# A change to a kernel

A Trainium2 kernel in Tile for eight cores. Each change is traced through the code before it is run; then its result is given, and at the end why.

## The inputs

From the reference program:

~~~python
kernel_name = 'mk_seq_postln_d1_jaxref_r8_f2b1ae'
~~~

The reference program's inputs, by name, type and shape, before any split over the cores:

~~~text
L0_attn_hidden_states: bfloat16 [2, 512, 512]
L0_attn_w_in: bfloat16 [1284, 512]
L0_attn_conv_w: bfloat16 [768, 4]
L0_attn_conv_b: bfloat16 [768]
L0_attn_A_log: bfloat16 [4]
L0_attn_D: bfloat16 [4]
L0_attn_dt_bias: bfloat16 [4]
L0_attn_w_out: bfloat16 [512, 512]
L0_attn_ln1_w: bfloat16 [512]
L0_attn_ln2_w: bfloat16 [512]
L0_attn_gate_w: bfloat16 [1792, 512]
L0_attn_up_w: bfloat16 [1792, 512]
L0_attn_down_w: bfloat16 [512, 1792]
L0_ffn_w_gate: bfloat16 [1376, 512]
L0_ffn_w_up: bfloat16 [1376, 512]
L0_ffn_w_down: bfloat16 [512, 1376]
~~~

## The kernel

This version passes the check below.

~~~python
import contextlib
import concourse.bass as bass
from concourse import mybir
ALL = ("core_a", "core_b", "hbm")
BF = mybir.dt.bfloat16
F32 = mybir.dt.float32
ACTF = mybir.ActivationFunctionType
OP = mybir.AluOpType
EPS = 1e-5
def input_shard_spec():
    return {
        "L0_attn_hidden_states": ("core_a", None, None),
        "L0_attn_A_log": (("core_b", "hbm"),),
        "L0_attn_D": (("core_b", "hbm"),),
        "L0_attn_dt_bias": (("core_b", "hbm"),),
        "L0_attn_w_out": (ALL, None),
        "L0_attn_gate_w": (ALL, None),
        "L0_attn_up_w": (ALL, None),
        "L0_attn_down_w": (ALL, None),
        "L0_ffn_w_gate": (ALL, None),
        "L0_ffn_w_up": (ALL, None),
        "L0_ffn_w_down": (ALL, None),
    }
def kernel(tc, ins, outs):
    with contextlib.ExitStack() as es:
        _body(es, tc, ins, outs)
def _body(es, tc, ins, outs):
    nc = tc.nc
    V, S, G, PE, SP = nc.vector, nc.scalar, nc.gpsimd, nc.tensor, nc.sync
    es.enter_context(nc.allow_non_contiguous_dma(reason="small parameter vectors"))
    pool = es.enter_context(tc.sbuf_pool(name="sb", bufs=1))
    psT = es.enter_context(tc.psum_pool(name="psT", bufs=2))
    psM = es.enter_context(tc.psum_pool(name="psM", bufs=6))
    es.enter_context(tc.manual_schedule())
    shared = dict(w_nat="q", fq="q", x_scaled="i", inter="i", gu_nat="s", sil="s", x_nat="g", gs="g", Am="a", fg="a", dg="f", finter="f", xo2="v", v2="v")
    def sb(shape, dtype, name):
        return pool.tile(shape, dtype, name=name, tag=shared.get(name, name))
    def trp():
        return psT.tile([128, 1024], BF, name="T", tag="T")
    def mmp():
        return psM.tile([128, 512], F32, name="mm", tag="mm")
    hid = ins["L0_attn_hidden_states"]
    w_in = ins["L0_attn_w_in"]
    wo_d = sb([128, 8, 256], BF, "wo_d")
    wa_d = sb([128, 8, 896], BF, "wa_d")
    wb_d = sb([128, 8, 896], BF, "wb_d")
    wd2 = sb([128, 8, 14 * 64], BF, "wd2")
    wd3 = sb([128, 8, 16 * 88], BF, "wd3")
    wd4 = sb([128, 8, 11 * 64], BF, "wd4")
    yr = sb([128, 8, 128], BF, "yr")
    fsr = sb([128, 8, 4], F32, "fsr")
    fin = sb([128, 8, 512], BF, "fin")
    xn_ = sb([128, 4, 512], BF, "x_nat")
    xr = hid[0, :, :].rearrange("(c p) d -> p c d", p=128)
    wn = sb([128, 4, 512], BF, "w_nat")
    SP.dma_start(out=xn_[:, 0:2, :], in_=xr[:, 0:2, :])
    S.dma_start(out=xn_[:, 2:4, :], in_=xr[:, 2:4, :])
    SP.dma_start(out=wn[:, 0:2, :], in_=w_in[512:768, :].rearrange("(j p) d -> p j d", p=128))
    h_s = SP.partition_id() % 4
    SP.dma_start(out=wn[:, 2, :], in_=w_in[bass.ds(h_s * 128 + 768, 128), :])
    SP.dma_start(out=wn[:, 3, :], in_=w_in[bass.ds(h_s * 128, 128), :])
    cw = sb([128, 3, 4], BF, "cw")
    cb = sb([128, 3], BF, "cb")
    SP.dma_start(out=cw[:, 0:2, :], in_=ins["L0_attn_conv_w"][0:256, :].rearrange("(j p) t -> p j t", p=128))
    SP.dma_start(out=cw[:, 2, :], in_=ins["L0_attn_conv_w"][bass.ds(h_s * 128 + 256, 128), :])
    gun = sb([112, 4, 512], BF, "gu_nat")
    S.preload_act_table_set("natural_log_exp_and_others")
    S.dma_start(out=gun[:, 0:2, :], in_=ins["L0_attn_gate_w"].rearrange("(j p) d -> p j d", p=112))
    SP.dma_start(out=gun[:, 2:4, :], in_=ins["L0_attn_up_w"].rearrange("(j p) d -> p j d", p=112))
    SP.dma_start(out=cb[:, 0:2], in_=ins["L0_attn_conv_b"][0:256].rearrange("(j p) -> p j", p=128))
    SP.dma_start(out=cb[:, 2:3], in_=ins["L0_attn_conv_b"][bass.ds(h_s * 128 + 256, 128)].unsqueeze(1))
    won = sb([64, 512], BF, "wo_nat")
    SP.dma_start(out=won[:], in_=ins["L0_attn_w_out"][:, :])
    x_own = sb([128, 512], BF, "x_own")
    SP.dma_start(out=x_own[:], in_=hid[0, bass.ds(h_s * 128, 128), :])
    fgn = sb([86, 4, 512], BF, "fg_nat")
    SP.dma_start(out=fgn[:, 0:2, :], in_=ins["L0_ffn_w_gate"].rearrange("(j p) d -> p j d", p=86))
    SP.dma_start(out=fgn[:, 2:4, :], in_=ins["L0_ffn_w_up"].rearrange("(j p) d -> p j d", p=86))
    fdn = sb([64, 1376], BF, "fd_nat")
    SP.dma_start(out=fdn[:], in_=ins["L0_ffn_w_down"][:, :])
    dn = sb([64, 1792], BF, "d_nat")
    SP.dma_start(out=dn[:], in_=ins["L0_attn_down_w"][:, :])
    idt = sb([128, 128], BF, "idt")
    ones = sb([128, 512], BF, "ones")
    V.memset(idt[:], 0.0)
    G.affine_select(out=idt[:], in_=idt[:], compare_op=OP.not_equal, fill=1.0, base=0, pattern=[[-1, 128]], channel_multiplier=1)
    V.memset(ones[:], 1.0)
    neg = sb([128, 128], BF, "neg")
    V.memset(neg[:], 0.0)
    wdt = sb([128, 4], BF, "wdt")
    G.dma_start(out=wdt[:], in_=w_in[bass.ds(G.partition_id() % 4 + 1280, 1), :].rearrange("o (k p) -> p (o k)", p=128))
    ln1 = sb([128, 4], BF, "ln1")
    G.dma_start(out=ln1[:], in_=ins["L0_attn_ln1_w"].rearrange("(k p) -> p k", p=128))
    hp = sb([128, 3], BF, "hp")
    for i, n in enumerate(["L0_attn_A_log", "L0_attn_D", "L0_attn_dt_bias"]):
        G.dma_start(out=hp[:, i : i + 1], in_=ins[n][:].unsqueeze(0).to_broadcast([128, 1]))
    ln2 = sb([128, 4], BF, "ln2")
    G.dma_start(out=ln2[:], in_=ins["L0_attn_ln2_w"].rearrange("(k p) -> p k", p=128))
    trim = sb([128, 512], BF, "trim")
    G.affine_select(out=trim[:], in_=ones[:], compare_op=OP.is_ge, fill=0.0, base=0, pattern=[[1, 512]], channel_multiplier=-1)
    strict = sb([128, 128], BF, "strict")
    G.affine_select(out=strict[:], in_=ones[:, 0:128], compare_op=OP.is_gt, fill=0.0, base=0, pattern=[[-1, 128]], channel_multiplier=1)
    G.affine_select(out=neg[:], in_=neg[:], compare_op=OP.is_ge, fill=-30000.0, base=0, pattern=[[1, 128]], channel_multiplier=-1)
    onef = sb([128, 128], F32, "onef")
    V.memset(onef[:], 1.0)
    ysrc = sb([128, 8, 128], BF, "ysrc")
    V.memset(ysrc[:], 0.0)
    fsum = sb([128, 4], F32, "fsum")
    V.memset(fsum[:], 0.0)
    epsc = sb([128, 1], F32, "epsc")
    V.memset(epsc[:], EPS)
    mhalf = sb([128, 128], F32, "mhalf")
    V.memset(mhalf[:], -0.5)
    pre = sb([128, 3, 515], BF, "pre")
    V.memset(pre[:, :, 0:3], 0.0)
    src3 = sb([128, 16, 88], BF, "src3")
    V.memset(src3[:, 12:16, :], 0.0)
    fdq = sb([64, 11, 8, 16], BF, "fdq")
    V.memset(fdq[:, 10, :, :], 192.0)
    cc = es.enter_context(
        tc.collective(
            replica_groups=[list(range(8))],
            shared_outs=[wo_d[:], wa_d[:], wb_d[:], wd2[:], wd3[:], wd4[:], yr[:], fsr[:], fin[:]],
            sems=9,
        )
    )
    def bcast(dst, src, slot, pat="R p f -> S p R f", **kw):
        mode = kw or dict(repeat=pat)
        inc = cc.remote_dma_broadcast_einops(dst, src, remote_sem=cc.sems[slot], **mode)
        cc.wait_inc(cc.sems[slot], inc, acquire=[dst])
    def flat(t):
        return t[:].rearrange("p m s -> p (m s)")
    def warm(n):
        p = mmp()
        for _ in range(n):
            PE.matmul(p[:], ones[:, 0:128], ones[:], start=True, stop=True)
    warm(6)
    ss1 = sb([128, 4], F32, "ss1")
    rs1 = sb([128, 4], F32, "rs1")
    junk = sb([128, 512], BF, "junk")
    junk2 = sb([128, 512], BF, "junk2")
    xT = sb([128, 4, 512], BF, "xT")
    xs_ = sb([128, 4, 512], BF, "x_scaled")
    wT = sb([128, 4, 4, 128], BF, "wT")
    ln1f = sb([128, 4], F32, "ln1f")
    ln2f = sb([128, 4], F32, "ln2f")
    def wtrans(jj):
        t = trp()
        for j in range(2):
            for k in range(4):
                o = (k * 2 + j) * 128
                PE.transpose(t[:, o : o + 128], wn[:, 2 * jj + j, k * 128 : k * 128 + 128], idt[:])
        return t
    def xtrans(cp):
        t = trp()
        for c in range(2):
            for k in range(4):
                o = (k * 2 + c) * 128
                PE.transpose(t[:, o : o + 128], xs_[:, 2 * cp + c, k * 128 : k * 128 + 128], idt[:])
        return t
    def xstat(cp):
        c = 2 * cp
        S.activation(junk[:], xn_[:, c, :], ACTF.Square, accum_out=ss1[:, c : c + 1])
        V.tensor_tensor_reduce(junk2[:], xn_[:, c + 1, :], xn_[:, c + 1, :], 1.0, 0.0, OP.mult, OP.add, ss1[:, c + 1 : c + 2])
        S.activation(rs1[:, c : c + 2], ss1[:, c : c + 2], ACTF.Ln, bias=epsc[:], scale=1.0 / 512)
        S.activation(rs1[:, c : c + 2], rs1[:, c : c + 2], ACTF.Exp, scale=-0.5)
    def xscale(cp):
        for c in (2 * cp, 2 * cp + 1):
            V.tensor_scalar(xs_[:, c, :], xn_[:, c, :], rs1[:, c : c + 1], None, OP.mult)
    xstat(0)
    xscale(0)
    xstat(1)
    V.tensor_copy(ln1f[:], ln1[:])
    xscale(1)
    t0 = xtrans(0)
    t1 = wtrans(0)
    V.tensor_copy(xT[:, :, 0:256], t0[:].rearrange("p (k r) -> p k r", k=4))
    for k in range(4):
        S.activation(wT[:, k, 0:2, :], t1[:, k * 256 : k * 256 + 256].rearrange("p (j r) -> p j r", j=2), ACTF.Copy, scale=ln1f[:, k : k + 1])
    t2 = xtrans(1)
    V.tensor_copy(xT[:, :, 256:512], t2[:].rearrange("p (k r) -> p k r", k=4))
    t3 = wtrans(1)
    for k in range(4):
        S.activation(wT[:, k, 2:4, :], t3[:, k * 256 : k * 256 + 256].rearrange("p (j r) -> p j r", j=2), ACTF.Copy, scale=ln1f[:, k : k + 1])
    hpf = sb([128, 3], F32, "hpf")
    cwf = sb([128, 3, 4], F32, "cwf")
    cbf = sb([128, 3], F32, "cbf")
    wdl = sb([128, 4], BF, "wdl")
    V.tensor_tensor(wdl[:], wdt[:], ln1[:], OP.mult)
    V.tensor_copy(hpf[:], hp[:])
    V.tensor_copy(cwf[:], cw[:])
    V.tensor_copy(cbf[:], cb[:])
    V.tensor_copy(ln2f[:], ln2[:])
    dg = sb([128, 13, 128], BF, "dg")
    for b in (1, 2, 0):
        for tp in range(4):
            (G if b == 0 else V).tensor_scalar(dg[:, b * 4 + tp, :], idt[:], cwf[:, b, tp : tp + 1], None, OP.mult)
    G.tensor_scalar(dg[:, 12, :], idt[:], hpf[:, 1:2], None, OP.mult)
    eA = sb([128, 1], F32, "eA")
    S.activation(eA[:], hpf[:, 0:1], ACTF.Exp)
    dtp = mmp()
    for c in range(4):
        for k in range(4):
            PE.matmul(dtp[:, c : c + 1], xT[:, k, c * 128 : c * 128 + 128], wdl[:, k : k + 1], start=k == 0, stop=k == 3)
    au = sb([128, 4], F32, "au")
    dt = sb([128, 4], F32, "dt")
    ru = sb([128, 4], F32, "ru")
    S.activation(au[:], dtp[:, 0:4], ACTF.Abs, bias=hpf[:, 2:3])
    V.tensor_scalar(ru[:], dtp[:, 0:4], hpf[:, 2:3], 0.0, OP.add, OP.max)
    S.activation(au[:], au[:], ACTF.Exp, scale=-1.0)
    S.activation(au[:], au[:], ACTF.Ln, bias=1.0)
    V.tensor_tensor(dt[:], au[:], ru[:], OP.add)
    aa = sb([128, 4], F32, "aa")
    V.tensor_scalar(aa[:], dt[:], eA[:], -1.0, OP.mult, OP.mult)
    Am = sb([128, 4, 512], BF, "Am")
    act = sb([128, 3, 512], BF, "act")
    zs = sb([128, 512], BF, "zs")
    def proj(b):
        p = mmp()
        for k in range(4):
            PE.matmul(p[:], wT[:, k, b, :], xT[:, k, :], start=k == 0, stop=k == 3)
        return p
    def gutrans(half):
        t = trp()
        for k in range(4):
            for g in range(2):
                o = (k * 2 + g) * 112
                PE.transpose(t[:, o : o + 112], gun[:, 2 * g + half, k * 128 : k * 128 + 128], idt[0:112, 0:112])
        return t
    def conv(b):
        p = mmp()
        for tp in range(4):
            PE.matmul(p[:], dg[:, b * 4 + tp, :], pre[:, b, tp : tp + 512], start=tp == 0, stop=tp == 3)
        return p
    srcA = sb([128, 16, 56], BF, "srcA")
    srcB = sb([128, 16, 56], BF, "srcB")
    srcO = sb([128, 64, 4], BF, "srcO")
    pb = proj(1)
    V.tensor_copy(pre[:, 1, 3:515], pb[:])
    S.preload_act_table_set("silu_and_others")
    pc = proj(2)
    for c in range(4):
        V.tensor_scalar(Am[:, c, 0 : 512 - 128 * c], trim[:, 0 : 512 - 128 * c], aa[:, c : c + 1], None, OP.mult)
    V.tensor_copy(pre[:, 2, 3:515], pc[:])
    tA = gutrans(0)
    for k in range(4):
        S.activation(
            srcA[:, :, k * 14 : k * 14 + 14].rearrange("p m s -> p s m"),
            tA[:, k * 224 : k * 224 + 224].rearrange("p (s m) -> p s m", m=16),
            ACTF.Copy,
            scale=ln2f[:, k : k + 1],
        )
    bcast(wa_d[:], flat(srcA), 0)
    px = proj(0)
    V.tensor_copy(pre[:, 0, 3:515], px[:])
    tO = trp()
    for k in range(4):
        PE.transpose(tO[:, k * 64 : k * 64 + 64], won[:, k * 128 : k * 128 + 128], idt[0:64, 0:64])
    S.copy(srcO[:].rearrange("p c h -> p h c"), tO[:, 0:256].rearrange("p (h c) -> p h c", h=4))
    V.tensor_reduce(fsum[0:86, 0:1], fgn[:, 0:2, :], mybir.AxisListType.XY, OP.add, apply_absolute_value=True)
    V.tensor_reduce(fsum[0:86, 1:2], fgn[:, 2:4, :], mybir.AxisListType.XY, OP.add, apply_absolute_value=True)
    V.tensor_reduce(fsum[0:64, 2:3], fdn[:], mybir.AxisListType.X, OP.add, apply_absolute_value=True)
    bcast(fsr[:], fsum[:], 1)
    bcast(wo_d[:], flat(srcO), 2)
    cvb = conv(1)
    S.activation(act[:, 1, :], cvb[:], ACTF.Silu, bias=cbf[:, 1:2])
    cvc = conv(2)
    S.activation(act[:, 2, :], cvc[:], ACTF.Silu, bias=cbf[:, 2:3])
    offs = [(0, 0), (1, 0), (2, 0), (1, 384)]
    Lm = sb([128, 3, 512], BF, "Lm")
    segs = [mmp(), mmp(), mmp()]
    for i in range(4):
        n = 512 - 128 * i
        bank, o = offs[i]
        PE.matmul(segs[bank][:, o : o + n], strict[:], Am[:, i, 0:n], start=True, stop=False)
        for j in range(i + 1, 4):
            m = 512 - 128 * j
            PE.matmul(segs[bank][:, o + n - m : o + n], ones[:, 0:128], Am[:, j, 0:m], start=False, stop=False)
        PE.matmul(segs[bank][:, o : o + 128], idt[:], neg[:], start=False, stop=True)
    cvx = conv(0)
    S.activation(act[:, 0, :], cvx[:], ACTF.Silu, bias=cbf[:, 0:1])
    pz = proj(3)
    S.activation(zs[:], pz[:], ACTF.Silu)
    S.preload_act_table_set("natural_log_exp_and_others")
    for bank, n in ((0, 512), (1, 512), (2, 256)):
        S.activation(Lm[:, bank, 0:n], segs[bank][:, 0:n], ACTF.Exp)
    S.preload_act_table_set("silu_and_others")
    tB = gutrans(1)
    V.tensor_tensor(
        srcB[:].rearrange("p m (k s) -> p k s m", k=4),
        tB[:, 0:896].rearrange("p (k s m) -> p k s m", k=4, m=16),
        ln2[:].unsqueeze(2).unsqueeze(3).to_broadcast([128, 4, 14, 16]),
        OP.mult,
    )
    xdt = sb([128, 4, 128], BF, "xdt")
    t = trp()
    for c in range(4):
        PE.transpose(t[:, c * 128 : c * 128 + 128], act[:, 0, c * 128 : c * 128 + 128], idt[:])
    V.tensor_tensor(xdt[:], t[:, 0:512].rearrange("p (c r) -> p c r", c=4), dt[:].unsqueeze(2).to_broadcast([128, 4, 128]), OP.mult)
    atts = [mmp(), mmp(), mmp()]
    am = sb([128, 3, 512], BF, "am")
    for i in range(4):
        n = 512 - 128 * i
        bank, o = offs[i]
        PE.matmul(atts[bank][:, o : o + n], act[:, 1, i * 128 : i * 128 + 128], act[:, 2, i * 128 : 512], start=True, stop=True)
    xoT = sb([128, 4, 128], BF, "xoT")
    t = trp()
    for k in range(4):
        PE.transpose(t[:, k * 128 : k * 128 + 128], x_own[:, k * 128 : k * 128 + 128], idt[:])
    S.copy(xoT[:], t[:, 0:512])
    dp = sb([64, 14, 8, 16], BF, "d_perm")
    for q in range(2):
        V.tensor_copy(
            dp[:, 7 * q : 7 * q + 7, :, :].rearrange("p b r m -> p r b m"),
            dn[:].rearrange("p (r b m) -> p r b m", r=8, m=16)[:, :, 7 * q : 7 * q + 7, :],
        )
    for bank, n in ((0, 512), (1, 512), (2, 256)):
        V.tensor_tensor(am[:, bank, 0:n], atts[bank][:, 0:n], Lm[:, bank, 0:n], OP.mult)
    yp = mmp()
    PE.matmul(yp[:], dg[:, 12, :], act[:, 0, :], start=True, stop=False)
    for i in range(4):
        n = 512 - 128 * i
        bank, o = offs[i]
        PE.matmul(yp[:, 512 - n : 512], xdt[:, i, :], am[:, bank, o : o + n], start=False, stop=i == 3)
    b_v = V.partition_id() // 4
    V.tensor_tensor(ysrc[:, bass.ds(b_v * 4, 4), :], yp[:].rearrange("p (c r) -> p c r", c=4), zs[:].rearrange("p (c r) -> p c r", c=4), OP.mult)
    bcast(yr[:], ysrc[:], 3, rearrange="R p S f -> S p R f")
    bcast(wb_d[:], flat(srcB), 4)
    src2 = sb([128, 14 * 64], BF, "src2")
    t = trp()
    for bi in range(14):
        PE.transpose(t[:, bi * 64 : bi * 64 + 64], dp[:, bi, :, :].rearrange("p r m -> p (r m)"), idt[0:64, 0:64])
    S.copy(src2[:], t[:, 0:896])
    bcast(wd2[:], src2[:], 5)
    fst = sb([128, 4], F32, "fst")
    V.tensor_reduce(fst[:], fsr[:].rearrange("p r f -> p f r"), mybir.AxisListType.X, OP.add)
    fsp = mmp()
    PE.matmul(fsp[:, 0:4], onef[:], fst[:], start=True, stop=True)
    fsc = sb([128, 4], F32, "fsc")
    V.tensor_scalar(fsc[:], fsp[:, 0:4], 1.0 / (1376 * 512), None, OP.mult)
    finv = sb([128, 4], F32, "finv")
    V.tensor_scalar(finv[:], fsc[:], EPS, None, OP.add)
    V.reciprocal(finv[:], finv[:])
    fq = sb([86, 4, 512], BF, "fq")
    for i in range(2):
        V.tensor_scalar(fq[:, 2 * i : 2 * i + 2, :], fgn[:, 2 * i : 2 * i + 2, :], finv[0:86, i : i + 1], 192.0, OP.mult, OP.add)
        V.tensor_scalar(fq[:, 2 * i : 2 * i + 2, :], fq[:, 2 * i : 2 * i + 2, :], 193.0, 191.0, OP.min, OP.max)
    xo2 = sb([128, 512], F32, "xo2")
    G.tensor_scalar(xo2[:], x_own[:], 2.0, None, OP.mult)
    def fqtrans(kk):
        t = trp()
        for k in range(2):
            for m in range(4):
                o = k * 344 + m * 86
                PE.transpose(t[:, o : o + 86], fq[:, m, (2 * kk + k) * 128 : (2 * kk + k) * 128 + 128], idt[0:86, 0:86])
        tv = t[:, 0:688].rearrange("p (s c) -> p s c", s=4)
        d = src3[:, :, kk * 44 : kk * 44 + 44].rearrange("p m (s b) -> p s b m", b=11)
        S.activation(d[:, :, 0:10, :], tv[:, :, 0:160].rearrange("p s (b m) -> p s b m", m=16), ACTF.Copy, bias=-192.0)
        S.activation(d[:, :, 10, 0:12], tv[:, :, 160:172], ACTF.Copy, bias=-192.0)
    fqtrans(0)
    fqtrans(1)
    bcast(wd3[:], flat(src3), 6)
    b_t = PE.partition_id() // 4
    wov = wo_d[:].rearrange("p r (c h) -> p h (r c)", h=4)
    def ych(h):
        return yr[:, bass.ds(b_t * 4 + h, 1), :].rearrange("p o f -> p (o f)")
    opT = mmp()
    for k in range(4):
        for h in range(4):
            PE.matmul(opT[:, k * 128 : k * 128 + 128], wov[:, h, k * 128 : k * 128 + 128], ych(h), start=h == 0, stop=h == 3)
    h1T = sb([128, 4, 128], BF, "h1T")
    V.tensor_tensor(h1T[:], opT[:].rearrange("p (k r) -> p k r", k=4), xoT[:], OP.add)
    sq = sb([128, 4, 128], BF, "sq")
    S.activation(sq[:], h1T[:], ACTF.Square)
    op = mmp()
    for h in range(4):
        PE.matmul(op[:], ych(h), wov[:, h, :], start=h == 0, stop=h == 3)
    fdv = fdn[:].rearrange("p (r c) -> p r c", r=8)
    fd_o = fdq[:, 0:10, :, :].rearrange("p b r m -> p r b m")
    inter = sb([128, 14, 128], BF, "inter")
    sil = sb([128, 14, 128], BF, "sil")
    gs = sb([128, 14, 128], BF, "gs")
    rsB = sb([128, 128], F32, "rsB")
    rs2 = sb([128, 1], F32, "rs2")
    wav = wa_d[:].rearrange("p r (m s) -> p s (r m)", s=56)
    wbv = wb_d[:].rearrange("p r (m s) -> p s (r m)", s=56)
    def gu(p, g, lo, hi):
        for bi in range(lo, hi):
            w = wav if bi < 7 else wbv
            for k in range(4):
                PE.matmul(p[:, (bi - lo) * 128 : (bi - lo) * 128 + 128], w[:, (k * 2 + g) * 7 + bi % 7, :], h1T[:, k, :], start=k == 0, stop=k == 3)
    groups = [(0, 4), (4, 7), (7, 11), (11, 14)]
    xh = sb([128, 512], F32, "xh")
    src4 = sb([128, 11 * 64], BF, "src4")
    for gi, (lo, hi) in enumerate(groups):
        n = (hi - lo) * 128
        pg = mmp()
        gu(pg, 0, lo, hi)
        if gi == 0:
            ssp = mmp()
            for k in range(4):
                PE.matmul(ssp[:, 0:128], ones[:, 0:128], sq[:, k, :], start=k == 0, stop=k == 3)
            for k in range(4):
                PE.matmul(ssp[:, 128:129], sq[:, k, :], ones[:, 0:1], start=k == 0, stop=k == 3)
            rst = sb([128, 129], F32, "rst")
            V.tensor_scalar(rst[:], ssp[:, 0:129], 1.0 / 512, EPS, OP.mult, OP.add)
            G.tensor_tensor(rsB[:], rst[:, 0:128], mhalf[:], OP.pow)
            G.tensor_tensor(rs2[:], rst[:, 128:129], mhalf[:, 0:1], OP.pow)
        pu = mmp()
        gu(pu, 1, lo, hi)
        V.tensor_tensor(gs[:, lo:hi, :], pg[:, 0:n].rearrange("p (b r) -> p b r", r=128), rsB[:].unsqueeze(1).to_broadcast([128, hi - lo, 128]), OP.mult)
        S.activation(sil[:, lo:hi, :], gs[:, lo:hi, :], ACTF.Silu)
        if gi == 0:
            V.tensor_tensor(xh[:], op[:], xo2[:], OP.add)
            V.tensor_scalar(fd_o, fdv[:, :, 0:160].rearrange("p r (b m) -> p r b m", m=16), finv[0:64, 2:3], 192.0, OP.mult, OP.add)
            V.tensor_scalar(fdq[:, 10, :, 0:12], fdv[:, :, 160:172], finv[0:64, 2:3], 192.0, OP.mult, OP.add)
        V.tensor_tensor(inter[:, lo:hi, :], pu[:, 0:n].rearrange("p (b r) -> p b r", r=128), sil[:, lo:hi, :], OP.mult)
        if gi == 1:
            V.tensor_scalar(fdq[:], fdq[:], 193.0, 191.0, OP.min, OP.max)
        if gi == 2:
            t = trp()
            for bi in range(11):
                PE.transpose(t[:, bi * 64 : bi * 64 + 64], fdq[:, bi, :, :].rearrange("p r m -> p (r m)"), idt[0:64, 0:64])
            S.activation(src4[:], t[:, 0:704], ACTF.Copy, bias=-192.0)
            bcast(wd4[:], src4[:], 7)
    mp = mmp()
    for bi in range(14):
        PE.matmul(mp[:], inter[:, bi, :], wd2[:, :, bi * 64 : bi * 64 + 64], start=bi == 0, stop=bi == 13)
    def stats(v, name):
        st = sb([128, 6], F32, name + "st")
        mv = sb([128, 2], F32, name + "mv")
        ve = sb([128, 1], F32, name + "ve")
        rs = sb([128, 1], F32, name + "rs")
        V.bn_stats(st[:], v[:])
        V.bn_aggr(mv[:], st[:])
        V.tensor_scalar(ve[:], mv[:, 1:2], EPS, None, OP.add)
        G.tensor_tensor(rs[:], ve[:], mhalf[:, 0:1], OP.pow)
        return mv, rs
    v1 = sb([128, 512], F32, "v1")
    V.scalar_tensor_tensor(v1[:], mp[:], rs2[:], xh[:], OP.mult, OP.add)
    mv, rsa = stats(v1, "a")
    xc = sb([128, 512], BF, "xc")
    V.tensor_scalar(xc[:], v1[:], mv[:, 0:1], None, OP.subtract)
    xcT = sb([128, 4, 128], BF, "xcT")
    t = trp()
    for k in range(4):
        PE.transpose(t[:, k * 128 : k * 128 + 128], xc[:, k * 128 : k * 128 + 128], idt[:])
    V.tensor_copy(xcT[:], t[:, 0:512].rearrange("p (k r) -> p k r", k=4))
    x2 = sb([128, 512], F32, "x2")
    V.tensor_scalar(x2[:], v1[:], mv[:, 0:1], rsa[:], OP.subtract, OP.mult)
    ftot = sb([128, 1], F32, "ftot")
    V.tensor_scalar(ftot[:], fsc[:, 0:1], fsc[:, 1:2], fsc[:, 2:3], OP.mult, OP.mult)
    V.tensor_scalar(ftot[:], ftot[:], rsa[:], rsa[:], OP.mult, OP.mult)
    fgv = wd3[:].rearrange("p r (m s) -> p s (r m)", s=88)
    finter = sb([128, 11, 128], BF, "finter")
    fg = sb([128, 11, 128], BF, "fg")
    for lo, hi in ((0, 4), (4, 8), (8, 11)):
        pg, pu = mmp(), mmp()
        for g, p in ((0, pg), (1, pu)):
            for bi in range(lo, hi):
                for k in range(4):
                    PE.matmul(p[:, (bi - lo) * 128 : (bi - lo) * 128 + 128], fgv[:, (k * 2 + g) * 11 + bi, :], xcT[:, k, :], start=k == 0, stop=k == 3)
        n = (hi - lo) * 128
        S.copy(fg[:, lo:hi, :], pg[:, 0:n])
        V.tensor_tensor(finter[:, lo:hi, :], pu[:, 0:n].rearrange("p (b r) -> p b r", r=128), fg[:, lo:hi, :], OP.mult)
    fp = mmp()
    for bi in range(11):
        PE.matmul(fp[:], finter[:, bi, :], wd4[:, :, bi * 64 : bi * 64 + 64], start=bi == 0, stop=bi == 10)
    v2 = sb([128, 512], F32, "v2")
    V.scalar_tensor_tensor(v2[:], fp[:], ftot[:], x2[:], OP.mult, OP.add)
    mv2, rsb = stats(v2, "b")
    o2 = sb([128, 512], BF, "o2")
    V.tensor_scalar(o2[:], v2[:], mv2[:, 0:1], rsb[:], OP.subtract, OP.mult)
    bcast(fin[:], o2[:], 8)
    SP.dma_start(out=outs[0][:].flatten_outer_dims().rearrange("(r p) f -> p r f", p=128), in_=fin[:])
~~~

## The check

Each version is built for the chip and then run in the instruction-level simulator with its race detector on. The run must end, and the outputs must be finite and agree with the reference within bounds. A version can fail by a data race, a semaphore race, a deadlock, NaN or inf, wrong values, a read of memory that it has not written, or a refusal by the build. The simulator fills memory that was never written with NaN and refuses most reads of bytes that still belong to an earlier tile. Tile gives a tile its slot at its first write; tiles of one tag take their slots in the order in which the code first writes them, while other ready work may be reordered; a deadlock over slots is found when the kernel is built.

## Change 1, to the kernel above

~~~diff
--- before.py
+++ after.py
@@ -1,6 +1,13 @@
 import contextlib
 import concourse.bass as bass
 from concourse import mybir
+from concourse.kernels.custom_comms.operand import DstId, remote_transfer
+from concourse.libnrt import (
+    TRN2_NUM_CORES_PER_NODE,
+    PhysicalAddress,
+    get_dma_mask_from_physical,
+    logical_to_physical_core_id,
+)
 ALL = ("core_a", "core_b", "hbm")
 BF = mybir.dt.bfloat16
 F32 = mybir.dt.float32
@@ -61,12 +68,12 @@
     SP.dma_start(out=wn[:, 3, :], in_=w_in[bass.ds(h_s * 128, 128), :])
     cw = sb([128, 3, 4], BF, "cw")
     cb = sb([128, 3], BF, "cb")
-    SP.dma_start(out=cw[:, 0:2, :], in_=ins["L0_attn_conv_w"][0:256, :].rearrange("(j p) t -> p j t", p=128))
-    SP.dma_start(out=cw[:, 2, :], in_=ins["L0_attn_conv_w"][bass.ds(h_s * 128 + 256, 128), :])
     gun = sb([112, 4, 512], BF, "gu_nat")
     S.preload_act_table_set("natural_log_exp_and_others")
     S.dma_start(out=gun[:, 0:2, :], in_=ins["L0_attn_gate_w"].rearrange("(j p) d -> p j d", p=112))
     SP.dma_start(out=gun[:, 2:4, :], in_=ins["L0_attn_up_w"].rearrange("(j p) d -> p j d", p=112))
+    SP.dma_start(out=cw[:, 0:2, :], in_=ins["L0_attn_conv_w"][0:256, :].rearrange("(j p) t -> p j t", p=128))
+    SP.dma_start(out=cw[:, 2, :], in_=ins["L0_attn_conv_w"][bass.ds(h_s * 128 + 256, 128), :])
     SP.dma_start(out=cb[:, 0:2], in_=ins["L0_attn_conv_b"][0:256].rearrange("(j p) -> p j", p=128))
     SP.dma_start(out=cb[:, 2:3], in_=ins["L0_attn_conv_b"][bass.ds(h_s * 128 + 256, 128)].unsqueeze(1))
     won = sb([64, 512], BF, "wo_nat")
@@ -82,13 +89,12 @@
     SP.dma_start(out=dn[:], in_=ins["L0_attn_down_w"][:, :])
     idt = sb([128, 128], BF, "idt")
     ones = sb([128, 512], BF, "ones")
+    V.memset(ones[:], 1.0)
     V.memset(idt[:], 0.0)
     G.affine_select(out=idt[:], in_=idt[:], compare_op=OP.not_equal, fill=1.0, base=0, pattern=[[-1, 128]], channel_multiplier=1)
-    V.memset(ones[:], 1.0)
     neg = sb([128, 128], BF, "neg")
     V.memset(neg[:], 0.0)
     wdt = sb([128, 4], BF, "wdt")
-    G.dma_start(out=wdt[:], in_=w_in[bass.ds(G.partition_id() % 4 + 1280, 1), :].rearrange("o (k p) -> p (o k)", p=128))
     ln1 = sb([128, 4], BF, "ln1")
     G.dma_start(out=ln1[:], in_=ins["L0_attn_ln1_w"].rearrange("(k p) -> p k", p=128))
     hp = sb([128, 3], BF, "hp")
@@ -96,6 +102,7 @@
         G.dma_start(out=hp[:, i : i + 1], in_=ins[n][:].unsqueeze(0).to_broadcast([128, 1]))
     ln2 = sb([128, 4], BF, "ln2")
     G.dma_start(out=ln2[:], in_=ins["L0_attn_ln2_w"].rearrange("(k p) -> p k", p=128))
+    G.dma_start(out=wdt[:], in_=w_in[bass.ds(G.partition_id() % 4 + 1280, 1), :].rearrange("o (k p) -> p (o k)", p=128))
     trim = sb([128, 512], BF, "trim")
     G.affine_select(out=trim[:], in_=ones[:], compare_op=OP.is_ge, fill=0.0, base=0, pattern=[[1, 512]], channel_multiplier=-1)
     strict = sb([128, 128], BF, "strict")
@@ -109,7 +116,7 @@
     V.memset(fsum[:], 0.0)
     epsc = sb([128, 1], F32, "epsc")
     V.memset(epsc[:], EPS)
-    mhalf = sb([128, 128], F32, "mhalf")
+    mhalf = sb([128, 1], F32, "mhalf")
     V.memset(mhalf[:], -0.5)
     pre = sb([128, 3, 515], BF, "pre")
     V.memset(pre[:, :, 0:3], 0.0)
@@ -134,7 +141,7 @@
         p = mmp()
         for _ in range(n):
             PE.matmul(p[:], ones[:, 0:128], ones[:], start=True, stop=True)
-    warm(6)
+    warm(8)
     ss1 = sb([128, 4], F32, "ss1")
     rs1 = sb([128, 4], F32, "rs1")
     junk = sb([128, 512], BF, "junk")
@@ -162,21 +169,26 @@
         c = 2 * cp
         S.activation(junk[:], xn_[:, c, :], ACTF.Square, accum_out=ss1[:, c : c + 1])
         V.tensor_tensor_reduce(junk2[:], xn_[:, c + 1, :], xn_[:, c + 1, :], 1.0, 0.0, OP.mult, OP.add, ss1[:, c + 1 : c + 2])
-        S.activation(rs1[:, c : c + 2], ss1[:, c : c + 2], ACTF.Ln, bias=epsc[:], scale=1.0 / 512)
-        S.activation(rs1[:, c : c + 2], rs1[:, c : c + 2], ACTF.Exp, scale=-0.5)
     def xscale(cp):
         for c in (2 * cp, 2 * cp + 1):
             V.tensor_scalar(xs_[:, c, :], xn_[:, c, :], rs1[:, c : c + 1], None, OP.mult)
+    def xrs(cp):
+        c = 2 * cp
+        S.activation(rs1[:, c : c + 2], ss1[:, c : c + 2], ACTF.Ln, bias=epsc[:], scale=1.0 / 512)
+        S.activation(rs1[:, c : c + 2], rs1[:, c : c + 2], ACTF.Exp, scale=-0.5)
     xstat(0)
+    xrs(0)
+    xstat(1)
+    xrs(1)
+    t1 = wtrans(0)
     xscale(0)
-    xstat(1)
+    t0 = xtrans(0)
     V.tensor_copy(ln1f[:], ln1[:])
-    xscale(1)
-    t0 = xtrans(0)
-    t1 = wtrans(0)
-    V.tensor_copy(xT[:, :, 0:256], t0[:].rearrange("p (k r) -> p k r", k=4))
+    V.tensor_copy(ln2f[:], ln2[:])
     for k in range(4):
         S.activation(wT[:, k, 0:2, :], t1[:, k * 256 : k * 256 + 256].rearrange("p (j r) -> p j r", j=2), ACTF.Copy, scale=ln1f[:, k : k + 1])
+    xscale(1)
+    V.tensor_copy(xT[:, :, 0:256], t0[:].rearrange("p (k r) -> p k r", k=4))
     t2 = xtrans(1)
     V.tensor_copy(xT[:, :, 256:512], t2[:].rearrange("p (k r) -> p k r", k=4))
     t3 = wtrans(1)
@@ -190,31 +202,24 @@
     V.tensor_copy(hpf[:], hp[:])
     V.tensor_copy(cwf[:], cw[:])
     V.tensor_copy(cbf[:], cb[:])
-    V.tensor_copy(ln2f[:], ln2[:])
     dg = sb([128, 13, 128], BF, "dg")
     for b in (1, 2, 0):
         for tp in range(4):
-            (G if b == 0 else V).tensor_scalar(dg[:, b * 4 + tp, :], idt[:], cwf[:, b, tp : tp + 1], None, OP.mult)
+            (V if b == 1 else G).tensor_scalar(dg[:, b * 4 + tp, :], idt[:], cwf[:, b, tp : tp + 1], None, OP.mult)
     G.tensor_scalar(dg[:, 12, :], idt[:], hpf[:, 1:2], None, OP.mult)
     eA = sb([128, 1], F32, "eA")
     S.activation(eA[:], hpf[:, 0:1], ACTF.Exp)
-    dtp = mmp()
-    for c in range(4):
-        for k in range(4):
-            PE.matmul(dtp[:, c : c + 1], xT[:, k, c * 128 : c * 128 + 128], wdl[:, k : k + 1], start=k == 0, stop=k == 3)
+    act = sb([128, 3, 512], BF, "act")
+    zs = sb([128, 512], BF, "zs")
+    srcA = sb([128, 16, 56], BF, "srcA")
+    srcB = sb([128, 16, 56], BF, "srcB")
+    srcO = sb([128, 64, 4], BF, "srcO")
     au = sb([128, 4], F32, "au")
     dt = sb([128, 4], F32, "dt")
     ru = sb([128, 4], F32, "ru")
-    S.activation(au[:], dtp[:, 0:4], ACTF.Abs, bias=hpf[:, 2:3])
-    V.tensor_scalar(ru[:], dtp[:, 0:4], hpf[:, 2:3], 0.0, OP.add, OP.max)
-    S.activation(au[:], au[:], ACTF.Exp, scale=-1.0)
-    S.activation(au[:], au[:], ACTF.Ln, bias=1.0)
-    V.tensor_tensor(dt[:], au[:], ru[:], OP.add)
     aa = sb([128, 4], F32, "aa")
-    V.tensor_scalar(aa[:], dt[:], eA[:], -1.0, OP.mult, OP.mult)
     Am = sb([128, 4, 512], BF, "Am")
-    act = sb([128, 3, 512], BF, "act")
-    zs = sb([128, 512], BF, "zs")
+    Lm = sb([128, 3, 512], BF, "Lm")
     def proj(b):
         p = mmp()
         for k in range(4):
@@ -227,47 +232,53 @@
                 o = (k * 2 + g) * 112
                 PE.transpose(t[:, o : o + 112], gun[:, 2 * g + half, k * 128 : k * 128 + 128], idt[0:112, 0:112])
         return t
+    def guevac(src, t):
+        V.tensor_tensor(
+            src[:].rearrange("p m (k s) -> p k s m", k=4),
+            t[:, 0:896].rearrange("p (k s m) -> p k s m", k=4, m=16),
+            ln2[:].unsqueeze(2).unsqueeze(3).to_broadcast([128, 4, 14, 16]),
+            OP.mult,
+        )
     def conv(b):
         p = mmp()
         for tp in range(4):
             PE.matmul(p[:], dg[:, b * 4 + tp, :], pre[:, b, tp : tp + 512], start=tp == 0, stop=tp == 3)
         return p
-    srcA = sb([128, 16, 56], BF, "srcA")
-    srcB = sb([128, 16, 56], BF, "srcB")
-    srcO = sb([128, 64, 4], BF, "srcO")
+    tA = gutrans(0)
+    guevac(srcA, tA)
+    bcast(wa_d[:], flat(srcA), 0)
+    dtp = mmp()
+    for c in range(4):
+        for k in range(4):
+            PE.matmul(dtp[:, c : c + 1], xT[:, k, c * 128 : c * 128 + 128], wdl[:, k : k + 1], start=k == 0, stop=k == 3)
     pb = proj(1)
+    pc = proj(2)
+    S.activation(au[:], dtp[:, 0:4], ACTF.Abs, bias=hpf[:, 2:3])
+    S.activation(au[:], au[:], ACTF.Exp, scale=-1.0)
+    S.activation(au[:], au[:], ACTF.Ln, bias=1.0)
+    S.preload_act_table_set("silu_and_others")
+    V.tensor_scalar(ru[:], dtp[:, 0:4], hpf[:, 2:3], 0.0, OP.add, OP.max)
     V.tensor_copy(pre[:, 1, 3:515], pb[:])
-    S.preload_act_table_set("silu_and_others")
-    pc = proj(2)
+    V.tensor_tensor(dt[:], au[:], ru[:], OP.add)
+    V.tensor_scalar(aa[:], dt[:], eA[:], -1.0, OP.mult, OP.mult)
+    V.tensor_copy(pre[:, 2, 3:515], pc[:])
+    px = proj(0)
     for c in range(4):
         V.tensor_scalar(Am[:, c, 0 : 512 - 128 * c], trim[:, 0 : 512 - 128 * c], aa[:, c : c + 1], None, OP.mult)
-    V.tensor_copy(pre[:, 2, 3:515], pc[:])
-    tA = gutrans(0)
-    for k in range(4):
-        S.activation(
-            srcA[:, :, k * 14 : k * 14 + 14].rearrange("p m s -> p s m"),
-            tA[:, k * 224 : k * 224 + 224].rearrange("p (s m) -> p s m", m=16),
-            ACTF.Copy,
-            scale=ln2f[:, k : k + 1],
-        )
-    bcast(wa_d[:], flat(srcA), 0)
-    px = proj(0)
     V.tensor_copy(pre[:, 0, 3:515], px[:])
     tO = trp()
     for k in range(4):
         PE.transpose(tO[:, k * 64 : k * 64 + 64], won[:, k * 128 : k * 128 + 128], idt[0:64, 0:64])
     S.copy(srcO[:].rearrange("p c h -> p h c"), tO[:, 0:256].rearrange("p (h c) -> p h c", h=4))
-    V.tensor_reduce(fsum[0:86, 0:1], fgn[:, 0:2, :], mybir.AxisListType.XY, OP.add, apply_absolute_value=True)
-    V.tensor_reduce(fsum[0:86, 1:2], fgn[:, 2:4, :], mybir.AxisListType.XY, OP.add, apply_absolute_value=True)
-    V.tensor_reduce(fsum[0:64, 2:3], fdn[:], mybir.AxisListType.X, OP.add, apply_absolute_value=True)
-    bcast(fsr[:], fsum[:], 1)
     bcast(wo_d[:], flat(srcO), 2)
     cvb = conv(1)
     S.activation(act[:, 1, :], cvb[:], ACTF.Silu, bias=cbf[:, 1:2])
     cvc = conv(2)
     S.activation(act[:, 2, :], cvc[:], ACTF.Silu, bias=cbf[:, 2:3])
+    cvx = conv(0)
+    S.activation(act[:, 0, :], cvx[:], ACTF.Silu, bias=cbf[:, 0:1])
+    tB = gutrans(1)
     offs = [(0, 0), (1, 0), (2, 0), (1, 384)]
-    Lm = sb([128, 3, 512], BF, "Lm")
     segs = [mmp(), mmp(), mmp()]
     for i in range(4):
         n = 512 - 128 * i
@@ -277,21 +288,14 @@
             m = 512 - 128 * j
             PE.matmul(segs[bank][:, o + n - m : o + n], ones[:, 0:128], Am[:, j, 0:m], start=False, stop=False)
         PE.matmul(segs[bank][:, o : o + 128], idt[:], neg[:], start=False, stop=True)
-    cvx = conv(0)
-    S.activation(act[:, 0, :], cvx[:], ACTF.Silu, bias=cbf[:, 0:1])
     pz = proj(3)
     S.activation(zs[:], pz[:], ACTF.Silu)
     S.preload_act_table_set("natural_log_exp_and_others")
     for bank, n in ((0, 512), (1, 512), (2, 256)):
         S.activation(Lm[:, bank, 0:n], segs[bank][:, 0:n], ACTF.Exp)
-    S.preload_act_table_set("silu_and_others")
-    tB = gutrans(1)
-    V.tensor_tensor(
-        srcB[:].rearrange("p m (k s) -> p k s m", k=4),
-        tB[:, 0:896].rearrange("p (k s m) -> p k s m", k=4, m=16),
-        ln2[:].unsqueeze(2).unsqueeze(3).to_broadcast([128, 4, 14, 16]),
-        OP.mult,
-    )
+    guevac(srcB, tB)
+    V.tensor_reduce(fsum[0:86, 0:1], fgn[:, 0:2, :], mybir.AxisListType.XY, OP.add, apply_absolute_value=True)
+    V.tensor_reduce(fsum[0:86, 1:2], fgn[:, 2:4, :], mybir.AxisListType.XY, OP.add, apply_absolute_value=True)
     xdt = sb([128, 4, 128], BF, "xdt")
     t = trp()
     for c in range(4):
@@ -308,12 +312,6 @@
     for k in range(4):
         PE.transpose(t[:, k * 128 : k * 128 + 128], x_own[:, k * 128 : k * 128 + 128], idt[:])
     S.copy(xoT[:], t[:, 0:512])
-    dp = sb([64, 14, 8, 16], BF, "d_perm")
-    for q in range(2):
-        V.tensor_copy(
-            dp[:, 7 * q : 7 * q + 7, :, :].rearrange("p b r m -> p r b m"),
-            dn[:].rearrange("p (r b m) -> p r b m", r=8, m=16)[:, :, 7 * q : 7 * q + 7, :],
-        )
     for bank, n in ((0, 512), (1, 512), (2, 256)):
         V.tensor_tensor(am[:, bank, 0:n], atts[bank][:, 0:n], Lm[:, bank, 0:n], OP.mult)
     yp = mmp()
@@ -324,27 +322,22 @@
         PE.matmul(yp[:, 512 - n : 512], xdt[:, i, :], am[:, bank, o : o + n], start=False, stop=i == 3)
     b_v = V.partition_id() // 4
     V.tensor_tensor(ysrc[:, bass.ds(b_v * 4, 4), :], yp[:].rearrange("p (c r) -> p c r", c=4), zs[:].rearrange("p (c r) -> p c r", c=4), OP.mult)
+    V.tensor_reduce(fsum[0:64, 2:3], fdn[:], mybir.AxisListType.X, OP.add, apply_absolute_value=True)
     bcast(yr[:], ysrc[:], 3, rearrange="R p S f -> S p R f")
+    bcast(fsr[:], fsum[:], 1)
     bcast(wb_d[:], flat(srcB), 4)
+    dp = sb([64, 14, 8, 16], BF, "d_perm")
+    for q in range(2):
+        V.tensor_copy(
+            dp[:, 7 * q : 7 * q + 7, :, :].rearrange("p b r m -> p r b m"),
+            dn[:].rearrange("p (r b m) -> p r b m", r=8, m=16)[:, :, 7 * q : 7 * q + 7, :],
+        )
     src2 = sb([128, 14 * 64], BF, "src2")
     t = trp()
     for bi in range(14):
         PE.transpose(t[:, bi * 64 : bi * 64 + 64], dp[:, bi, :, :].rearrange("p r m -> p (r m)"), idt[0:64, 0:64])
     S.copy(src2[:], t[:, 0:896])
     bcast(wd2[:], src2[:], 5)
-    fst = sb([128, 4], F32, "fst")
-    V.tensor_reduce(fst[:], fsr[:].rearrange("p r f -> p f r"), mybir.AxisListType.X, OP.add)
-    fsp = mmp()
-    PE.matmul(fsp[:, 0:4], onef[:], fst[:], start=True, stop=True)
-    fsc = sb([128, 4], F32, "fsc")
-    V.tensor_scalar(fsc[:], fsp[:, 0:4], 1.0 / (1376 * 512), None, OP.mult)
-    finv = sb([128, 4], F32, "finv")
-    V.tensor_scalar(finv[:], fsc[:], EPS, None, OP.add)
-    V.reciprocal(finv[:], finv[:])
-    fq = sb([86, 4, 512], BF, "fq")
-    for i in range(2):
-        V.tensor_scalar(fq[:, 2 * i : 2 * i + 2, :], fgn[:, 2 * i : 2 * i + 2, :], finv[0:86, i : i + 1], 192.0, OP.mult, OP.add)
-        V.tensor_scalar(fq[:, 2 * i : 2 * i + 2, :], fq[:, 2 * i : 2 * i + 2, :], 193.0, 191.0, OP.min, OP.max)
     xo2 = sb([128, 512], F32, "xo2")
     G.tensor_scalar(xo2[:], x_own[:], 2.0, None, OP.mult)
     def fqtrans(kk):
@@ -357,9 +350,6 @@
         d = src3[:, :, kk * 44 : kk * 44 + 44].rearrange("p m (s b) -> p s b m", b=11)
         S.activation(d[:, :, 0:10, :], tv[:, :, 0:160].rearrange("p s (b m) -> p s b m", m=16), ACTF.Copy, bias=-192.0)
         S.activation(d[:, :, 10, 0:12], tv[:, :, 160:172], ACTF.Copy, bias=-192.0)
-    fqtrans(0)
-    fqtrans(1)
-    bcast(wd3[:], flat(src3), 6)
     b_t = PE.partition_id() // 4
     wov = wo_d[:].rearrange("p r (c h) -> p h (r c)", h=4)
     def ych(h):
@@ -375,13 +365,26 @@
     op = mmp()
     for h in range(4):
         PE.matmul(op[:], ych(h), wov[:, h, :], start=h == 0, stop=h == 3)
+    fst = sb([128, 4], F32, "fst")
+    V.tensor_reduce(fst[:], fsr[:].rearrange("p r f -> p f r"), mybir.AxisListType.X, OP.add)
+    fsp = mmp()
+    PE.matmul(fsp[:, 0:4], onef[:], fst[:], start=True, stop=True)
+    fsc = sb([128, 4], F32, "fsc")
+    V.tensor_scalar(fsc[:], fsp[:, 0:4], 1.0 / (1376 * 512), None, OP.mult)
+    finv = sb([128, 4], F32, "finv")
+    V.tensor_scalar(finv[:], fsc[:], EPS, None, OP.add)
+    V.reciprocal(finv[:], finv[:])
+    fq = sb([86, 4, 512], BF, "fq")
+    for i in range(2):
+        V.tensor_scalar(fq[:, 2 * i : 2 * i + 2, :], fgn[:, 2 * i : 2 * i + 2, :], finv[0:86, i : i + 1], 192.0, OP.mult, OP.add)
+        V.tensor_scalar(fq[:, 2 * i : 2 * i + 2, :], fq[:, 2 * i : 2 * i + 2, :], 193.0, 191.0, OP.min, OP.max)
     fdv = fdn[:].rearrange("p (r c) -> p r c", r=8)
     fd_o = fdq[:, 0:10, :, :].rearrange("p b r m -> p r b m")
     inter = sb([128, 14, 128], BF, "inter")
     sil = sb([128, 14, 128], BF, "sil")
     gs = sb([128, 14, 128], BF, "gs")
-    rsB = sb([128, 128], F32, "rsB")
-    rs2 = sb([128, 1], F32, "rs2")
+    rsB = sb([128, 129], F32, "rsB")
+    rs2 = rsB[:, 128:129]
     wav = wa_d[:].rearrange("p r (m s) -> p s (r m)", s=56)
     wbv = wb_d[:].rearrange("p r (m s) -> p s (r m)", s=56)
     def gu(p, g, lo, hi):
@@ -403,12 +406,12 @@
             for k in range(4):
                 PE.matmul(ssp[:, 128:129], sq[:, k, :], ones[:, 0:1], start=k == 0, stop=k == 3)
             rst = sb([128, 129], F32, "rst")
-            V.tensor_scalar(rst[:], ssp[:, 0:129], 1.0 / 512, EPS, OP.mult, OP.add)
-            G.tensor_tensor(rsB[:], rst[:, 0:128], mhalf[:], OP.pow)
-            G.tensor_tensor(rs2[:], rst[:, 128:129], mhalf[:, 0:1], OP.pow)
+            S.activation(rst[:], ssp[:, 0:129], ACTF.Ln, bias=epsc[:], scale=1.0 / 512)
+            S.activation(rsB[:], rst[:], ACTF.Exp, scale=-0.5)
+            S.preload_act_table_set("silu_and_others")
         pu = mmp()
         gu(pu, 1, lo, hi)
-        V.tensor_tensor(gs[:, lo:hi, :], pg[:, 0:n].rearrange("p (b r) -> p b r", r=128), rsB[:].unsqueeze(1).to_broadcast([128, hi - lo, 128]), OP.mult)
+        V.tensor_tensor(gs[:, lo:hi, :], pg[:, 0:n].rearrange("p (b r) -> p b r", r=128), rsB[:, 0:128].unsqueeze(1).to_broadcast([128, hi - lo, 128]), OP.mult)
         S.activation(sil[:, lo:hi, :], gs[:, lo:hi, :], ACTF.Silu)
         if gi == 0:
             V.tensor_tensor(xh[:], op[:], xo2[:], OP.add)
@@ -417,6 +420,10 @@
         V.tensor_tensor(inter[:, lo:hi, :], pu[:, 0:n].rearrange("p (b r) -> p b r", r=128), sil[:, lo:hi, :], OP.mult)
         if gi == 1:
             V.tensor_scalar(fdq[:], fdq[:], 193.0, 191.0, OP.min, OP.max)
+        if gi == 1:
+            fqtrans(0)
+            fqtrans(1)
+            bcast(wd3[:], flat(src3), 6)
         if gi == 2:
             t = trp()
             for bi in range(11):
@@ -426,6 +433,7 @@
     mp = mmp()
     for bi in range(14):
         PE.matmul(mp[:], inter[:, bi, :], wd2[:, :, bi * 64 : bi * 64 + 64], start=bi == 0, stop=bi == 13)
+    warm(5)
     def stats(v, name):
         st = sb([128, 6], F32, name + "st")
         mv = sb([128, 2], F32, name + "mv")
@@ -434,10 +442,10 @@
         V.bn_stats(st[:], v[:])
         V.bn_aggr(mv[:], st[:])
         V.tensor_scalar(ve[:], mv[:, 1:2], EPS, None, OP.add)
-        G.tensor_tensor(rs[:], ve[:], mhalf[:, 0:1], OP.pow)
+        G.tensor_tensor(rs[:], ve[:], mhalf[:], OP.pow)
         return mv, rs
     v1 = sb([128, 512], F32, "v1")
-    V.scalar_tensor_tensor(v1[:], mp[:], rs2[:], xh[:], OP.mult, OP.add)
+    V.scalar_tensor_tensor(v1[:], mp[:], rs2, xh[:], OP.mult, OP.add)
     mv, rsa = stats(v1, "a")
     xc = sb([128, 512], BF, "xc")
     V.tensor_scalar(xc[:], v1[:], mv[:, 0:1], None, OP.subtract)
@@ -471,5 +479,27 @@
     mv2, rsb = stats(v2, "b")
     o2 = sb([128, 512], BF, "o2")
     V.tensor_scalar(o2[:], v2[:], mv2[:, 0:1], rsb[:], OP.subtract, OP.mult)
-    bcast(fin[:], o2[:], 8)
+    def phys(lg, node):
+        return logical_to_physical_core_id(lg, node, trn_type="TRN2")
+    n_node = TRN2_NUM_CORES_PER_NODE
+    same = all(phys(lg, 0) == phys(lg, 1) for lg in range(n_node))
+    for arm in tc.SwitchCoreId([mybir.EngineType.Pool], n=n_node if same else 4 * n_node):
+        rank, node = arm.logical % 8, arm.node_id_4
+        first = arm.logical % n_node - rank
+        dst = phys(first, node)
+        pa = PhysicalAddress.from_phys(dst)
+        cc.remote_dma_fused(
+            [
+                remote_transfer(
+                    dst_ids=[DstId(rid=pa.rid, pnc=pa.pnc)],
+                    dma_engine_mask=get_dma_mask_from_physical(arm.pa.phys, dst),
+                    remote_sem=cc.sems[8].sem,
+                    src=o2[:],
+                    dst=fin[:, rank, :],
+                )
+            ]
+        )
+        if rank == 0:
+            inc = sum(bin(get_dma_mask_from_physical(phys(first + r, node), dst)).count("1") for r in range(8))
+            cc.wait_inc(cc.sems[8], inc, acquire=[fin[:]])
     SP.dma_start(out=outs[0][:].flatten_outer_dims().rearrange("(r p) f -> p r f", p=128), in_=fin[:])
~~~

### Trace

1. Hunks in diff order.
- Imports: `DstId`, `remote_transfer`, physical-core helpers.
- `cw` DMAs move below the `gu_nat` loads; `wdt` DMA moves below `ln2`; `ones` memset moves first.
- `mhalf` shrinks from [128,128] to [128,1]; `warm(8)` replaces `warm(6)`.
- `xstat` splits into `xstat` and `xrs`; `wtrans(0)` precedes `xtrans(0)` (tag T, 2 slots); `ln2f` moves up.
- Taps `dg` block 2 move from V to G.
- `dtp`, `gutrans(0)`, softplus, `Am` reorder; `guevac` evacuates `srcA` on V with `ln2`.
- `conv(0)` and `gutrans(1)` move before `segs`; one silu preload is dropped.
- `fsum` reductions, broadcast slot 1, `dp`, the `fsp` block and `fq` move later; `fqtrans` and slot 6 move into `gi == 1`.
- `rsB` becomes [128,129]; `rs2` is a view; the G pow becomes S Ln and Exp.
- `warm(5)` follows `mp`.
- The last broadcast becomes a per-core switch, sending `o2` to one core's `fin`, with `sems[8]`.

2. Early reorder. Is anything read before its write? `ones` is written before `affine_select` into `trim` and before `warm`. `wdt` is loaded before `wdl`, `cw` before `cwf`, and `ln1f` is copied before the S copies that scale by it. `xrs(0)` follows both writers of `ss1[:, 0:2]`, and `xscale(0)` follows `xrs(0)`. `xs_` chunks 2 and 3 are written by `xscale(1)` before `xtrans(1)`. Closed by those line positions.

3. Tag T, two slots. First writes run t1, t0, t2, t3, tA, tO, tB, xdt, xoT, src2, fq0, fq1, fd, xcT. Can PE wait on a reader that waits on PE? t2 takes t1's slot: the S copies need `ln1f`, which V writes after `xscale(0)` and before its copy of t0. V's copy of t0 needs only `xtrans(0)`, already ahead on PE. t3 waits for that copy. tA waits for V's copy of t2, and tO for S's copies of t3. tB waits for `guevac(srcA, tA)`, early on V. xdt waits for `S.copy(srcO...)`. xoT waits for `guevac(srcB, tB)`, which V meets before the `xdt` product. Later, fq0 follows xoT's copy, fq1 follows src2's copy, and the fd tile follows fq0's S reads. No cycle.

4. Tag mm, six slots. Order: warm, dtp, pb, pc, px, cvb; then cvc on warm, cvx on dtp, segs on pb, pc, px, and pz on cvb. cvx waits for Abs and `ru`, both placed before `conv(0)` and needing only `dtp`. The segs wait for the three `pre` copies, which precede. S order is Silu cvb, cvc, cvx, pz, then Exp of the segs. atts take cvc, cvx and pz, whose Silu S runs before the Exps. yp, opT and op likely take segs 0, 1 and 2, which wait for Exp, whose inputs PE has already issued.

5. From there: fsp, pg0 and ssp likely use the atts slots; pu0 uses yp, pg1 uses opT, pu1 uses fsp. pu1 waits for `fsc`, a V line before `gs` of gi 0 that needs fsp only. pg2 waits for the Ln of ssp, and pu2 waits for `gs` of gi 0. The later groups wait only for readers whose inputs PE has already issued. mp and `warm(5)` wait only for consumed group tiles. `warm(5)` has no reader, just like the first warm, and touches no live bank. Closed.

6. SBUF shared tags. `fq` shares "q" with `w_nat`, whose last reads are in `wtrans(1)`, far ahead. `sil` shares "s" with `gu_nat`; `gutrans(1)` is earlier. `gs` follows the x reads, `inter` follows `xtrans(1)`, and `finter` follows every use of `dg`. No shared tag has its order reversed.

7. Moved `fsum` work. Could slot 1 send a column not yet written? Columns 0 and 1 are reduced after `guevac(srcB, tB)`, column 2 after `ysrc`; `bcast(fsr[:], fsum[:], 1)` follows all three, and the remaining rows are zero from the memset. Slots 3 and 1 swap order, yet each has its own semaphore. `fst` reads `fsr` after that acquire. `finv` exists before `fq` and before `fdq` in gi 0. `fdq` is clamped in gi 1 and transposed in gi 2. `src3` is sent after both `fqtrans` calls, well before `fgv` is read. Closed.

8. Operand legality. G gains only SBUF operands (`idt`, `cwf`, `dg`). `guevac` has one PSUM tensor, `t`, and one SBUF tensor, `ln2`, within the one-PSUM-input rule of the Trainium skill's PSUM page. Its dims mirror the earlier `srcB` expression. `mhalf[:]` [128,1] matches `ve`. `rs2` is [128,1] F32, written by Exp over all 129 columns. `rst` comes from Ln(x/512 + eps), then exp(-0.5·ln), equal to the power. Sums of squares are nonnegative and eps keeps the argument positive.

9. Activation sets. After `zs`, the log/exp set stays active: Exp for `Lm`, copies, Square, Ln, Exp, then the silu preload, then `sil`. The Trainium skill's ScalarE page puts cheap copy-like functions in every set and has a back-end pass place loads; Square has the same budget class as those. Softplus ends before its silu preload, and `eA` is also before it. Closed.

10. Final transfer on rank 0. For senders r = 0..7, each writes `fin[:, r, :]`, so eight disjoint 512-column slices fill [128,8,512]. Rank 0 waits for the sum of the eight mask popcounts, using the same mask function with source `phys(first + r, node)` that each sender uses for itself. No slice or sender is omitted. `acquire=[fin[:]]` precedes the SP output DMA. Slot 8 has no other use. Whether `remote_dma_fused` adds one per mask bit lies in its builder, not printed; the chosen sum says so consistently.

11. Final transfer on ranks 1 to 7. Every arm's `dst` is rank 0 of its group, so who writes `fin` on rank 3? Nobody. The unconditional `SP.dma_start(... in_=fin[:])` there copies unwritten bytes to that core's `outs[0]`. They would be NaN. Does that reach the check? The kernel states no output sharding, and formerly every core wrote an identical full output, so one core's copy suffices if the comparison takes rank 0. The `if rank == 0` guard is built around exactly that. The lines settling which copies are compared, and whether a plain DMA read of unwritten bytes is refused, are not printed. This remains open: it would be G or E if all copies count.

12. Weighing. Slot orders, tags and moved data all close. The riskiest access is the output DMA's read of `fin`. On rank 0 it is closed by `cc.wait_inc(cc.sems[8], inc, acquire=[fin[:]])`; on the other ranks it reads unwritten bytes that matter only if those copies are examined. The forecast leans to a pass, with real doubt on that line.

Verdict before the run: it passes the check (chance of passing: 62 in 100).

### Result

The version read memory that it had not written, or went out of bounds.

~~~text
concourse.bass_interp.WorkerFailure: Worker process crashed during simulation: 3 (exit code 1), 4 (exit code 1), 5 (exit code 1), 7 (exit code 1), 8 (exit code 1)
Worker 3 raised RuntimeError: Attempt to read data for sbuf tensor fin_113 (id: 14) accessed memory that's uninitialized
(The other workers' errors are in this exception's `raised`, and on stderr.)
~~~

## Why change 1 failed

Another version passed the same check. Against the failing version:

~~~diff
--- before.py
+++ after.py
@@ -502,4 +502,5 @@
         if rank == 0:
             inc = sum(bin(get_dma_mask_from_physical(phys(first + r, node), dst)).count("1") for r in range(8))
             cc.wait_inc(cc.sems[8], inc, acquire=[fin[:]])
-    SP.dma_start(out=outs[0][:].flatten_outer_dims().rearrange("(r p) f -> p r f", p=128), in_=fin[:])
+    with tc.If(SP.partition_id() == 0):
+        SP.dma_start(out=outs[0][:].flatten_outer_dims().rearrange("(r p) f -> p r f", p=128), in_=fin[:])
~~~

Every arm computes `dst = phys(first, node)`, the core of rank 0, so all eight senders write `dst=fin[:, rank, :]` into rank 0's `fin` alone. Before the change `bcast(fin[:], o2[:], 8)` pushed every slice to every core. Now nothing writes `fin` on ranks 1 to 7, and `cc.wait_inc(..., acquire=[fin[:]])` stands only under `if rank == 0`. The last line, `SP.dma_start(out=outs[0]..., in_=fin[:])`, still runs on every core and reads all of it. The message names `fin_113` as uninitialized in worker 3, with 4, 5, 7 and 8 crashing too; why others are not listed the message does not say.

The rule is the check's own, stated in its text and confirmed by the message: a read of never-written SBUF by a DMA such as this store fails.

The repair wraps that store in `with tc.If(SP.partition_id() == 0):`, so only the core that received the slices reads them. This removes the bad read; it is a cure, since rank 0's arm still acquires `fin` for the store after the join. `cc.wait_inc` executes nothing itself: it makes later accesses of `fin` wait for the announced count, and an access after the join waits for the largest count over the arms. Such a wait puts no bytes in `fin` on ranks 1 to 7.

On a chip those cores would copy leftover SBUF bytes into their own `outs[0]`. Whether that harms anything depends on whether those copies are used, which neither the code nor a skill page settles.

The trace in hindsight. Step 11 reached the very line and then left it open. It said the bytes "would be NaN" and called the refusal of the read "not printed"; step 12 said that they "matter only if those copies are examined". The check's text prints it: a version fails by "a read of memory that it has not written". The read itself fails, whatever is compared afterwards, so step 11 should have closed on a failure by that read, and step 12's lean to a pass rested on the same error.

Step 5 holds: fsp likely takes the slot of atts 0, pg0 that of atts 1 and ssp that of atts 2, and pu0 takes that of yp. Step 1's "one silu preload is dropped" is wrong: the preload after the `Lm` Exp moves into gi 0, after the Exp that writes `rsB`, and the code still has two. Step 9's claim that Square has "the same budget class as those" proves no set membership; the ScalarE page's back-end load pass is what covers it. Step 11 also makes the failure depend on "if all copies count", but the read fails whichever copy is compared.

To carry over. When an all-to-all broadcast becomes a gather to one core, check every later read of the destination on the cores that no longer receive anything; if nothing else has written it there, a read such as this store's fails this check even if its result is never compared.
